# Limiting how many row scatters run at once on the gpsimd queue, and moving the first expert group's row load, hidden, down and send steps later in unit 3

A Trainium2 kernel in raw Bass, reviewed for correctness before it was run.

## The reference

~~~python
import numpy as np
import jax
import jax.numpy as jnp
def _softmax(x, axis=-1):
    return jax.nn.softmax(x, axis=axis)
def _gelu(x):
    return jax.nn.gelu(x, approximate=True)
def _silu(x):
    return jax.nn.silu(x)
def _sigmoid(x):
    return jax.nn.sigmoid(x)
def _layernorm(x, axis=-1, eps=1e-05):
    m = jnp.mean(x, axis=axis, keepdims=True)
    v = jnp.var(x, axis=axis, keepdims=True)
    return (x - m) / jnp.sqrt(v + eps)
def _scatter_add(tgt, idx, src, axis=0):
    return tgt.at[idx].add(src)
def _segment_sum(src, seg, n):
    return jax.ops.segment_sum(src, seg, n)
kernel_name = 'mk_prb_d1_jaxref_r8_dca872'
def setup_inputs(seed: int=0):
    np.random.seed(seed)
    _w = jnp.asarray
    def _L0_attn_setup():
        import jax, jax.numpy as jnp
        import numpy as np
        EMB = 128
        HEADS = 16
        HEAD_SIZE = EMB // HEADS
        B, T = (2, 256)
        key = jax.random.key(seed)
        k1, k2, k3 = jax.random.split(key, 3)
        x = jax.random.normal(k1, (B, T, EMB), dtype=jnp.float32)
        w_qkv = jax.random.normal(k2, (EMB, 3 * EMB), dtype=jnp.float32) * EMB ** (-0.5)
        w_proj = jax.random.normal(k3, (EMB, EMB), dtype=jnp.float32) * EMB ** (-0.5)
        b_proj = jnp.zeros((EMB,), dtype=jnp.float32)
        return {'x': x, 'w_qkv': w_qkv, 'w_proj': w_proj, 'b_proj': b_proj}
    _L0_attn_in = _L0_attn_setup()
    def _L0_ffn_setup():
        import jax, jax.numpy as jnp
        import numpy as np
        HIDDEN = 128
        INTER = 512
        N_EXPERTS = 8
        TOP_K = 2
        INIT_STD = 0.02
        key = jax.random.key(seed)
        ks = jax.random.split(key, 6)
        x = jax.random.normal(ks[0], (2, 128, HIDDEN), dtype=jnp.float32)
        Wg = jax.random.normal(ks[1], (N_EXPERTS, HIDDEN), dtype=jnp.float32) * INIT_STD
        W1 = jax.random.normal(ks[2], (N_EXPERTS, HIDDEN, INTER), dtype=jnp.float32) * INIT_STD
        b1 = jnp.zeros((N_EXPERTS, INTER), dtype=jnp.float32)
        W2 = jax.random.normal(ks[3], (N_EXPERTS, INTER, HIDDEN), dtype=jnp.float32) * INIT_STD
        b2 = jnp.zeros((N_EXPERTS, HIDDEN), dtype=jnp.float32)
        return {'x': x, 'Wg': Wg, 'W1': W1, 'b1': b1, 'W2': W2, 'b2': b2}
    _L0_ffn_in = _L0_ffn_setup()
    _d = {'L0_attn_x': _L0_attn_in['x'], 'L0_attn_w_qkv': _L0_attn_in['w_qkv'], 'L0_attn_w_proj': _L0_attn_in['w_proj'], 'L0_attn_b_proj': _L0_attn_in['b_proj'], 'L0_ffn_Wg': _L0_ffn_in['Wg'], 'L0_ffn_W1': _L0_ffn_in['W1'], 'L0_ffn_b1': _L0_ffn_in['b1'], 'L0_ffn_W2': _L0_ffn_in['W2'], 'L0_ffn_b2': _L0_ffn_in['b2']}
    _x0 = _d['L0_attn_x']
    _d['L0_attn_x'] = jax.random.normal(jax.random.fold_in(jax.random.key(seed), 1), (4, 1024, 128), dtype=_x0.dtype)
    del _x0
    return _d
def reference(L0_attn_x, L0_attn_w_qkv, L0_attn_w_proj, L0_attn_b_proj, L0_ffn_Wg, L0_ffn_W1, L0_ffn_b1, L0_ffn_W2, L0_ffn_b2):
    def _L0_attn_ref(x, w_qkv, w_proj, b_proj):
        import jax, jax.numpy as jnp
        import numpy as np
        EMB = 128
        HEADS = 16
        HEAD_SIZE = EMB // HEADS
        B, T = (2, 256)
        Bb, Tt, C = x.shape
        qkv = x @ w_qkv
        q, k, v = jnp.split(qkv, 3, axis=-1)
        q = q.reshape(Bb, Tt, HEADS, HEAD_SIZE).transpose(0, 2, 1, 3)
        k = k.reshape(Bb, Tt, HEADS, HEAD_SIZE).transpose(0, 2, 1, 3)
        v = v.reshape(Bb, Tt, HEADS, HEAD_SIZE).transpose(0, 2, 1, 3)
        scale = HEAD_SIZE ** (-0.5)
        wei = jnp.einsum('bhqd,bhkd->bhqk', q, k) * scale
        causal = jnp.tril(jnp.ones((Tt, Tt), dtype=bool))
        wei = jnp.where(causal, wei, -jnp.inf)
        wei = jax.nn.softmax(wei, axis=-1)
        out = jnp.einsum('bhqk,bhkd->bhqd', wei, v)
        out = out.transpose(0, 2, 1, 3).reshape(Bb, Tt, C)
        out = out @ w_proj + b_proj
        return out
    def _L0_ffn_ref(x, Wg, W1, b1, W2, b2):
        import jax, jax.numpy as jnp
        import numpy as np
        HIDDEN = 128
        INTER = 512
        N_EXPERTS = 8
        TOP_K = 2
        INIT_STD = 0.02
        orig_shape = x.shape
        xt = x.reshape(-1, HIDDEN)
        T = xt.shape[0]
        logits = xt @ Wg.T
        topk_logits, topk_idx = jax.lax.top_k(logits, TOP_K)
        w = jax.nn.softmax(topk_logits, axis=-1)
        rows = jnp.arange(T)[:, None]
        gates = jnp.zeros((T, N_EXPERTS), xt.dtype).at[rows, topk_idx].add(w)
        h = jnp.einsum('th,ehi->tei', xt, W1) + b1
        h = jax.nn.gelu(h, approximate=False)
        o = jnp.einsum('tei,eih->teh', h, W2) + b2
        y = jnp.einsum('te,teh->th', gates, o)
        return y.reshape(orig_shape)
    x = L0_attn_x
    xn = _layernorm(x, axis=-1)
    x = x + _L0_attn_ref(xn, L0_attn_w_qkv, L0_attn_w_proj, L0_attn_b_proj) + _L0_ffn_ref(xn, L0_ffn_Wg, L0_ffn_W1, L0_ffn_b1, L0_ffn_W2, L0_ffn_b2)
    return x
_drawn_inputs = setup_inputs
def setup_inputs(seed=0):
    import zlib
    import numpy as np
    out = dict(_drawn_inputs(seed))
    spreads = {'L0_attn_b_proj': (0.0, 0.1), 'L0_ffn_b1': (0.0, 0.483), 'L0_ffn_b2': (0.0, 0.1)}
    factors = {}
    for name, (base, spread) in spreads.items():
        noise = np.random.default_rng([zlib.crc32(name.encode()), seed]).standard_normal(out[name].shape)
        drawn = base * np.exp(spread * noise) if base else spread * noise
        out[name] = jnp.asarray(drawn.astype(out[name].dtype))
    for name, factor in factors.items():
        out[name] = (out[name] * factor).astype(out[name].dtype)
    return out
~~~

## The kernel before

This version passed the check below.

Parts that the change does not touch are left out, as marked.

~~~python
from contextlib import ExitStack
import concourse.bass as bass
import numpy as np
from concourse import mybir
F32 = mybir.dt.float32
F32R = mybir.dt.float32r
BF16 = mybir.dt.bfloat16
I32 = mybir.dt.int32
ACT = mybir.ActivationFunctionType
ALU = mybir.AluOpType
AX = mybir.AxisListType
B, T, C = 4, 1024, 128
TOK = B * T
P = 128
NT = TOK // P
TPB = T // P
H, D = 16, 8
HG = 4
G4 = H // HG
UNITS = B * G4
E, I = 8, 512
CH = I // P
W = 512
EPS = 1e-5
SCALE = float(D) ** -0.5
LOW = -3.0e38
MASKED = -1.0e30
BK = 256
TOPK = 2
NBLK = (TOPK * TOK - E) // BK + E
GB = 4
FILL = 384
SLOTS = NBLK * BK
XW = C + 1
SPARE = 6
BACK = TOPK * TOK + SPARE * P
THR = TOK // BK
VD = D + 1
VPAD = 32
K_ID, K_MASK, K_U, K_ONE = 0, P, P + W, 2 * P + W
K_RANK = 3 * P + W
K_THR = K_RANK + E
K_LOWER = K_THR + THR
K_BLK = K_LOWER + E * E
K_DEST = K_BLK + NBLK
CONSTS = K_DEST + TOPK * NT + SPARE
SUB = []
for c_, j_ in ((0, 0), (1, 0), (1, 4)):
    if c_ and not j_:
        SUB += [(1, [(j, W, W, 0)]) for j in range(4)]
    else:
        SUB += [(c_, [(j_, P * j_, W, 0)]), (c_, [(j_ + 1, P * j_ + P, 3 * P, 0), (j_ + 3, P * j_ + 3 * P, P, 3 * P)]),
                (c_, [(j_ + 2, P * j_ + 2 * P, 2 * P, 0)])]
NS = len(SUB)
COLS = [sum(x[2] for x in pieces) for c, pieces in SUB]
DIAG = [s for s, (c, pieces) in enumerate(SUB) if pieces[0][1] == P * pieces[0][0]]
SECOND = 3
MAXES = [[(0, 0, P, 0), (2, 0, 3 * P, 0)], [(3, 0, W, 0)], [(1, 0, 2 * P, 0), (5, W, 2 * P, 0)]] + \
        [[(i, 0, W, 1)] for i in range(4, TPB)] + [[(4, W, P, 0), (6, W, 3 * P, 0)], [(7, W, W, 0)]]
NM = HG * len(MAXES)
HALF_M = HG * 3
EARLY_M = 18
FFN_UNIT = list(range(3, UNITS - 1))
GROUP_OF = {u: f for f, u in enumerate(FFN_UNIT)}
NGRP = len(FFN_UNIT)
FIRST = [NBLK * f // NGRP for f in range(NGRP + 1)]
VG_TILES = [[TPB * b + t for t in x] for b in range(B) for x in ((0, 1, 2), (3, 4, 5), (6, 7))]
NORM_TILES = [range(0, 4), range(4, 8)] + [range(TPB * b, TPB * b + TPB) for b in range(1, B)]
PIECES = 13
CLEAR_FROM, CLEAR_UNTIL = (1, 0), (3, SECOND)
SCATTER_FROM, SCATTER_STEPS = 9, 20
VECTOR_NORMS = 3
BESIDE_M = 3
ROUTE = 12
def scatters_in(n, s):
    return CLEAR_FROM <= (n, s) < CLEAR_UNTIL
def blocks_of(f):
    return range(FIRST[f], FIRST[f + 1])
def uses(f, i):
    return sum(FIRST[g + 1] - FIRST[g] > i for g in range(f + 1))
def user_before(f, i):
    for g in range(f - 1, -1, -1):
        if FIRST[g + 1] - FIRST[g] > i:
            return g, FIRST[g] + i
    return None
def sent(lane, f):
    return len(range(lane, BK // P * FIRST[f], SPARE))
def half_of(f, i):
    return [b for b in blocks_of(f) if (b - FIRST[f]) // 2 == i]
def maxima():
    return [("max", n, m) for n in range(UNITS) for m in range(NM)]
def with_negations(group):
    return list(group) + [("negate", x[1], int(x[2] == NM - 1)) for x in group if x[2] in (HALF_M - 1, NM - 1)]
def setup_parts():
    parts = [("stats", 0), ("stats", 1), ("weights",), ("norm", 0), ("norm", 1), ("warm", -1, -3, 11)]
    parts += [("xt", 0), ("warm", -1, -2, 3), ("xt", 1)]
    parts += [("qk", 0, j, c) for c in range(2) for j in range(2)]
    parts += [("relay", 0)] + [("fetch", e) for e in range(E)] + [("relay", 1)]
    parts += [("vg", 0), ("stats", 2), ("vg", 1), ("vg", 2), ("stats", 3), ("norm", 2), ("norm", 3)]
    parts.append(("warm", -1, 0, 6))
    early = maxima()[:EARLY_M]
    for i, x in enumerate(early):
        parts.extend(AHEAD.get(i, []))
        parts.extend(with_negations([x]))
        if i + 1 == HALF_M + 1:
            parts.append(("rows", 0, 0))
    parts.extend(AHEAD[EARLY_M])
    return parts
AHEAD = {0: [("xt", 2)], 2: [("xt", 3)], 4: [("stats", 4), ("norm", 4), ("vg", 3)], 6: [("vg", 4)], 7: [("vg", 5)],
         8: [("xt", 4)], 10: [("xt", 5)], 12: [("vg", 6)], 13: [("vg", 7)], 14: [("vg", 8)], 16: [("xt", 6)],
         EARLY_M: [("xt", 7), ("vg", 9), ("vg", 10), ("vg", 11)]}
BESIDE = {
# ... lines 113 to 123 left out
}
def row_phase(n, s, maxima):
    low, high = [x for x in maxima if x[2] % HG < 2], [x for x in maxima if x[2] % HG >= 2]
    first = [(low, 1), (high, 0)] if len(low) >= len(high) else [(high, 0), (low, 1)]
    parts = []
    for beside, half in first:
        parts += beside[:1] + [("scores", n, s, half)] + beside[1:]
    return parts
def counts(n):
    if n in GROUP_OF and GROUP_OF[n] > 0:
        rest = NM - BESIDE_M * len(blocks_of(GROUP_OF[n]))
        return [rest * (i + 1) // NS - rest * i // NS for i in range(NS)]
    first = [9, 9] if n == 0 else [5, 4]
    rest = 0 if n == UNITS - 1 else 27 - (BESIDE_M * len(blocks_of(0)) if n == FFN_UNIT[0] else 0)
    return first + [rest * (i + 1) // 8 - rest * i // 8 for i in range(8)]
def unit_parts(n, stream):
    parts, f, nf = [], GROUP_OF.get(n), GROUP_OF.get(n + 1)
    late_rows = []
    def take(count):
        group = with_negations([next(stream) for _ in range(count)])
        late_rows.extend(("rows",) + x[1:] for x in group if x[0] == "negate")
        return group
    def late_values():
        if n > 0:
            parts.extend([("values", n - 1, NS - 1), ("evacuate", n - 1, 1)])
    if n >= 1 and n + 2 < UNITS:
        parts.append(("relay", n + 2))
    if f:
        for b in blocks_of(f):
            parts.append(("hidden", f, b))
            if b - FIRST[f] == 1:
                late_values()
            parts.extend(take(BESIDE_M))
        if f + 1 < NGRP:
            parts.append(("load_up", f + 1))
    subs = [(b, u) for b in blocks_of(f) for u in range(BK // P)] if f is not None else []
    step_of = [6, 6, 7, 7, 8, 8] if f == 0 else list(range(2, 8)) if len(subs) == 6 else list(range(1, 9))
    for s in range(NS):
        due, late_rows[:] = list(late_rows), []
        group = take(counts(n)[s])
        parts.append(("step", n, s))
        only = [x for x in group if x[0] == "max"]
        parts.extend(row_phase(n, s, only[:4]))
        parts.extend(x for x in group if x not in only[:4])
        if s == 0 and not f:
            late_values()
        if nf and s in (8, 9):
            parts.append(("rows_in", nf, s - 8))
        if s > 0:
            parts.append(("values", n, s - 1))
        parts.extend(due)
        parts.extend(BESIDE.get((n, s), []))
        if s == 1 and n > 0:
            parts.append(("turn", n - 1, 1))
        parts.extend(("send", f) + x for x, at in zip(subs, step_of) if at == s - 1)
        parts.extend(("down", f) + x for x, at in zip(subs, step_of) if at == s)
        if s == SECOND:
            parts.append(("evacuate", n, 0))
        if s == 3 and n % G4 == 0 and n > 0:
            parts.append(("columns", n // G4 - 1, 1))
        if s == 5:
            parts.append(("turn", n, 0))
        if s in (4, 6) and (n == 6 or (n % G4 == 0 and n > G4)):
            parts.append(("project", 0 if n == 6 else n // G4 - 1, s // 2 - 2))
        if s in (2, 3, 4, 5) and n % G4 == 1 and n // G4 + 1 < B:
            parts.append(("qk", n // G4 + 1, s % 2, s // 2 - 1))
        if s == 7 and n % G4 == G4 - 1:
            parts.append(("columns", n // G4, 0))
        if s == NS - 1 and n == UNITS - 1:
            parts.append(("project", B - 1, 0))
        if (n, s) in ((2, 3), (2, 7)):
            parts.append(("load_up", 0) if s == 3 else ("load_down", 0))
        if f == 0 and s == 2:
            parts.append(("load_rows", 0))
        if f == 0 and s in (3, 5, 7, 8):
            parts.append(("reload", (3, 5, 7, 8).index(s)))
        if f == 0 and s in (4, 5):
            parts.append(("rows_in", 0, s - 4))
        if f == 0 and s == 5:
            for b in blocks_of(0):
                parts.append(("hidden", 0, b))
                parts.extend(take(BESIDE_M))
            parts.append(("load_up", 1))
        if s == (9 if f == 0 else 8) and f is not None and f + 1 < NGRP:
            parts.append(("load_down", f + 1))
        if nf and s == 6:
            parts.append(("load_rows", nf))
        step = NS * n + s - SCATTER_FROM
        if 0 <= step < SCATTER_STEPS:
            parts.extend([("scatter", 0, 0)] * (TOPK * NT * (step + 1) // SCATTER_STEPS - TOPK * NT * step // SCATTER_STEPS))
        if n == UNITS - 1 and s in (0, 2):
            parts.extend(("fetch_back", b) for b in range(B) if (b > 0) == (s > 0))
        if n == UNITS - 1 and s in (2, 4, 6, 8):
            b = (2, 4, 6, 8).index(s)
            parts.append(("combine", b))
            if b < B - 1:
                parts.append(("store", b, 0))
    parts.extend(late_rows)
    return parts
def aim(n, s):
    if (n, s) == (0, 0):
        return 0
    return 2900 if n in GROUP_OF else 3300 if n == UNITS - 1 else 4000
def array_use(part):
    what = part[0]
    if what == "scores":
        return COLS[part[2]] // 2
    if what == "values":
        return 4 * COLS[part[2]]
    if what == "max":
        return W // 4
    return {"turn": 1024, "xt": 1024, "columns": 1024, "rows_in": 1024, "project": 2048, "down": 2048, "rows": 256,
            "qk": 3 * W, "vg": 9 * (C + E), "hidden": 12 * BK}.get(what, 0)
def fill(parts):
    out = []
    for i, x in enumerate(parts):
        if x[0] != "step":
            out.append(x)
            continue
        end = next((j for j in range(i + 1, len(parts)) if parts[j][0] == "step" or parts[j][0] == "hidden"), len(parts))
        n, s = x[1:]
        short = aim(n, s) - sum(array_use(y) for y in parts[i:end])
# ... lines 246 to 248 left out
def schedule():
# ... lines 250 to 256 left out
    parts = fill(parts)
    scatters = iter([(t, k) for k in range(TOPK) for t in range(NT)])
    return [("scatter",) + next(scatters) if x[0] == "scatter" else x for x in parts]
SCHED = schedule()
FREES = {"xt": "D", "qk": "D", "vg": "A", "max": "D", "prefix": "D", "rows": "A", "turn": "D", "columns": "A",
         "project": "D", "rows_in": "D", "down": "D"}
AUX = [x for x in SCHED if x[0] in FREES]
AUXI = {x: i for i, x in enumerate(AUX)}
NEXT_AUX = {x: next((y for y in SCHED[i:] if y[0] in FREES), None) for i, x in enumerate(SCHED) if x[0] == "warm"}
D_AFTER = {x: sum(FREES[y[0]] == "D" for y in AUX[:i + 1]) for i, x in enumerate(AUX)}
A_AFTER = {x: sum(FREES[y[0]] == "A" for y in AUX[:i + 1]) for i, x in enumerate(AUX)}
PAIRS = [x for x in SCHED if x[0] in ("scores", "hidden")]
PAIRI = {x: i for i, x in enumerate(PAIRS)}
HIGH = {x: i for i, x in enumerate(x for x in SCHED if x[0] in ("xt", "qk", "rows_in"))}
NORMS = {x: i for i, x in enumerate(x for x in SCHED if x[0] == "norm")}
STATS = {x: i for i, x in enumerate(x for x in SCHED if x[0] == "stats")}
XT = {x: i for i, x in enumerate(x for x in SCHED if x[0] == "xt")}
VALS = {x: i for i, x in enumerate(x for x in SCHED if x[0] == "values")}
EVAC = {x: i for i, x in enumerate(x for x in SCHED if x[0] == "evacuate")}
SELS = {x: i for i, x in enumerate(x for x in SCHED if x[0] == "scores" and x[2] in DIAG and not scatters_in(*x[1:3]))}
CLEARS = {x: i for i, x in enumerate(x for x in SCHED if x[0] == "scores" and x[2] in DIAG and scatters_in(*x[1:3]))}
TURNS = {x: i for i, x in enumerate(x for x in SCHED if x[0] == "turn")}
PROJ = {x: i for i, x in enumerate(x for x in SCHED if x[0] == "project")}
ROWS = {x: i for i, x in enumerate(x for x in SCHED if x[0] == "rows")}
RELAYS = [x for x in SCHED if x[0] == "relay"]
LAST_MAX = {(n, c): max(D_AFTER["max", n, m] for m in (range(HALF_M) if c == 0 else range(HALF_M, NM)))
            for n in range(UNITS) for c in range(2)}
PACED = {x: [y for y in SCHED[:i] if y[0] == "scores"][-1] for i, x in enumerate(SCHED)
         if x[0] == "scatter" and any(y[0] == "scores" for y in SCHED[:i])}
def both(table, n, s):
    return max(table["scores", n, s, half] for half in range(2)) + 1
# ... lines 288 to 294 left out
def bcast(ap, n):
    return ap.unsqueeze(len(ap.shape)).to_broadcast([*ap.shape, n])
def mid(ap, n):
    return ap.unsqueeze(1).to_broadcast([ap.shape[0], n, ap.shape[1]])
def layer_kernel(nc, x, w_qkv, w_proj, b_proj, Wg, W1, b1, W2, b2, consts, out):
    ctx = ExitStack()
    with ctx:
        def sb(name, shape, dt=F32):
            return ctx.enter_context(nc.sbuf_tensor(name, shape, dt))
        def sem(name):
            return ctx.enter_context(nc.semaphore(name))
# ... lines 306 to 310 left out
        blk_no = cst[0:1, K_BLK:K_BLK + NBLK]
        dest = [cst[:, K_DEST + NT * k:K_DEST + NT * k + NT] for k in range(TOPK)]
        spare = cst[:, K_DEST + TOPK * NT:K_DEST + TOPK * NT + SPARE]
        wall = sb("wall", [P, 3 * C + E])
        wh, wl = sb("wh", [P, 3 * C + E], F32R), sb("wl", [P, 3 * C + E], F32R)
        wp = sb("wp", [P, C])
        smallT, b2sum = sb("smallT", [P, 72]), sb("b2sum", [P, C])
        b1T, wgT = smallT[:, 0:32], smallT[:, 64:72]
        xrow = sb("xrow", [P, NT, XW])
        xn = xrow[:, :, 0:C]
        xh, xl = sb("xh", [P, TOK], F32R), sb("xl", [P, TOK], F32R)
# ... lines 322 to 325 left out
        zero = cmask[:, 0:C]
        v = sb("v", [P, NT * H * VD + VPAD])
        probs = sb("probs", [P, 2, HG, W])
        maxes, mrow = sb("maxes", [P, TPB, 2, HG]), sb("mrow", [P, 4, HG])
# ... lines 330 to 341 left out
        eb = sb("eb", [1, NBLK], I32)
        r12, posi = (wall[:, TOPK * NT * i:TOPK * NT * (i + 1)].rearrange("p (k t) -> p k t", k=TOPK) for i in range(2))
        posi = posi.bitcast(I32)
        w1_in = hid[:, :, :, :].rearrange("p a b c -> p (a b c)").rearrange("p (e i) -> p e i", i=I)
# ... lines 346 to 352 left out
        def gtile(i):
            return tmp[:, i * NT * E:(i + 1) * NT * E].rearrange("p (t e) -> p t e", e=E)
        norms = tmp[:, 6 * NT * E:]
        stats, meanvar = (norms[:, a * NT:(a + k) * NT].rearrange("p (t s) -> p t s", s=k) for a, k in ((0, 6), (6, 2)))
        rstd, veps = norms[:, 8 * NT:9 * NT], norms[:, 9 * NT:10 * NT]
        logits, eq, first1, rest, first2, slotv = (gtile(i) for i in range(6))
        scan = [attnT[:, 416 * i:416 * i + 416].rearrange("p (t e) -> p t e", e=E) for i in range(2)]
# ... lines 360 to 367 left out
        sc = [ctx.enter_context(nc.psum_tensor(f"sc{i}", [P, 2, W], F32)) for i in range(2)]
        aux = [ctx.enter_context(nc.psum_tensor(f"aux{i}", [P, W], F32)) for i in range(3)]
        ov = ctx.enter_context(nc.psum_tensor("ov", [P, W], F32))
        w1_scr = nc.dram_tensor("w1_scr", [E, P, 2 * I], F32, kind="Internal").ap()
        b1_scr = nc.dram_tensor("b1_scr", [P, E, CH], F32, kind="Internal").ap()
        b2_scr = nc.dram_tensor("b2_scr", [E, C], F32, kind="Internal").ap()
        xs = nc.dram_tensor("xs", [SLOTS, XW], F32, kind="Internal").ap()
        ys = nc.dram_tensor("ys", [BACK, C], F32, kind="Internal").ap()
        x_v = x.rearrange("b (t p) c -> p b t c", p=P)
        out_v = out.rearrange("b (t p) c -> p b t c", p=P)
        x_loaded = [sem(f"x_loaded{i}") for i in range(len(NORM_TILES))]
        c_loaded, s_loaded, w_loaded = sem("c_loaded"), sem("s_loaded"), sem("w_loaded")
        w1_loaded, p_loaded, b_stored, xs_zero = sem("w1_loaded"), sem("p_loaded"), sem("b_stored"), sem("xs_zero")
        b_loaded, b_summed = sem("b_loaded"), sem("b_summed")
        chain, small_zero, smallT_ready, smallT_done = sem("chain"), sem("small_zero"), sem("smallT_ready"), sem("smallT_done")
        pchain, mv_ready, rstd_ready = sem("pchain"), sem("mv_ready"), sem("rstd_ready")
        xn_ready = [sem(f"xn_ready{i}") for i in range(len(NORM_TILES))]
        wall_ready, wh_done, wl_done = sem("wall_ready"), sem("wh_done"), sem("wl_done")
        w1h_done, w1l_done, w1_stored = sem("w1h_done"), sem("w1l_done"), sem("w1_stored")
        zeroed, zrow_zero, v_ones = sem("zeroed"), sem("zrow_zero"), sem("v_ones")
        cnt_ready, dlt_ready, ex_ready, slots_ready = sem("cnt_ready"), sem("dlt_ready"), sem("ex_ready"), sem("slots_ready")
        scattered, reloaded, gathered = sem("scattered"), [sem(f"reloaded{b}") for b in range(B)], [sem(f"gathered{b}") for b in range(B)]
        relayed = [sem(f"relayed{i}") for i in range(3)]
        aux_ready, aux_d, aux_a, high_done = sem("aux_ready"), sem("aux_d"), sem("aux_a"), sem("high_done")
# ... lines 392 to 405 left out
        def _(sp):
            for i, tiles in enumerate(NORM_TILES):
                t0, m = tiles[0], len(tiles)
                sp.dma_start(xn[:, t0:t0 + m, :], x_v[:, t0 // TPB, t0 % TPB:t0 % TPB + m]).then_inc(x_loaded[i], 16)
                if i == 1:
# ... lines 411 to 417 left out
            for part in SCHED:
                what = part[0]
                if what == "relay":
                    n = part[1]
                    i, rows = n % 3, slice(32 * (n % G4), 32 * (n % G4) + 32)
                    if n < 3:
                        sp.wait_ge(zeroed, 7)
                    else:
                        sp.wait_ge(sc_ready, both(PAIRI, n - 3, NS - 1))
                    if n % G4 == 0:
# ... lines 428 to 460 left out
                elif what == "reload":
                    b = part[1]
                    if b == 0:
                        sp.wait_ge(scattered, 16 * TOPK * NT)
                    sp.dma_start(res[:, TPB * b:TPB * b + TPB, :], x_v[:, b]).then_inc(reloaded[b], 16)
                elif what == "load_rows":
                    f = part[1]
                    if f == 0:
                        sp.wait_ge(scattered, 16 * TOPK * NT)
                    else:
                        sp.wait_ge(aux_ready, AUXI["rows_in", f - 1, 1] + 1)
                        sp.wait_ge(back_ready, f)
                    sp.dma_start(xsin[:, 0:2 * len(blocks_of(f)), :],
                                 xs[BK * FIRST[f]:BK * FIRST[f + 1]].rearrange("(t p) c -> p t c", p=P)) \
                        .then_inc(rows_loaded, 16)
# ... lines 476 to 509 left out
                elif what == "store":
                    b, c = part[1:]
                    tiles = range(TPB) if b < B - 1 else range(4 * c, 4 * c + 4)
                    if b < B - 1:
                        sp.wait_ge(comb2_done, b + 1)
                    else:
                        sp.wait_ge(aux_d, D_AFTER["project", b, c])
                    t0, m = tiles[0], len(tiles)
                    sp.dma_start(out_v[:, b, t0:t0 + m], res[:, TPB * b + t0:TPB * b + t0 + m, :]).then_inc(stored, 16)
            sp.wait_ge(stored, 16 * (B + 1))
        @block.gpsimd
        def _(pool):
# ... lines 522 to 529 left out
            for part in SCHED:
                what = part[0]
                if what == "stats":
                    i = part[1]
                    t = slice(NORM_TILES[i][0], NORM_TILES[i][-1] + 1)
                    pool.wait_ge(mv_ready, i + 1)
                    nc.gpsimd.tensor_scalar(veps[:, t], meanvar[:, t, 1], EPS, None, ALU.add).then_inc(pchain, 1)
                    chains += 1
                    pool.wait_ge(pchain, chains)
                    nc.gpsimd.tensor_tensor(rstd[:, t], veps[:, t], half_[:, 0:len(NORM_TILES[i])], ALU.pow) \
                        .then_inc(rstd_ready, 1)
                elif what == "norm" and part[1] >= VECTOR_NORMS:
                    i = part[1]
                    pool.wait_ge(rstd_ready, i + 1)
                    for t in NORM_TILES[i]:
                        last_ = nc.gpsimd.tensor_scalar(xn[:, t, :], xn[:, t, :], meanvar[:, t, 0:1], rstd[:, t:t + 1],
                                                        ALU.subtract, ALU.mult)
                        if t % 4 == 3:
                            last_.then_inc(xn_ready[i], 1)
                elif what == "weights":
                    pool.wait_ge(wh_done, 1)
                    nc.gpsimd.tensor_tensor(wl[:, :], wall[:, :], wh[:, :].bitcast(F32), ALU.subtract).then_inc(wl_done, 1)
                    pool.wait_ge(b_loaded, 32)
                    nc.gpsimd.tensor_tensor(b2s, b2s, bps, ALU.add).then_inc(b_summed, 1)
                    nc.gpsimd.memset(zrow[:, :, 0:C], 0.0).then_inc(zrow_zero, 1)
                    pool.wait_ge(c_loaded, 16)
                    nc.gpsimd.tensor_copy(zrow[:, :, C], spare).then_inc(dest_set, 1)
                    nc.gpsimd.tensor_copy(xrow[:, :, C], dest[0]).then_inc(dest_set, 1)
                elif what == "w1":
                    e = part[1]
                    pool.wait_ge(w1h_done, e + 1)
                    nc.gpsimd.tensor_tensor(w1b[e % GB][:, 1, :], w1_in[:, e, :], w1b[e % GB][:, 0, :].bitcast(F32),
                                            ALU.subtract).then_inc(w1l_done, 1)
                elif what == "scatter":
                    t, k = part[1:]
                    if part in PACED:
                        pool.wait_ge(sc_done, PAIRI[PACED[part]] + 1)
                    if (t, k) == (0, 0):
                        pool.wait_ge(slots_ready, 1)
                        for i, tiles in enumerate(NORM_TILES):
                            pool.wait_ge(xn_ready[i], len(tiles) // 4)
                        pool.wait_ge(xs_zero, 16 * PIECES)
                    if (t, k) == (0, 1):
                        pool.wait_ge(scattered, 16 * NT)
                        nc.gpsimd.tensor_copy(xrow[:, :, C], dest[1]).then_inc(dest_set, 1)
                        pool.wait_ge(dest_set, 3)
                    nc.gpsimd.indirect_dma_start(
                        out=xs[:, :], out_offset=bass.IndirectOffsetOnAxis(ap=posi[:, k, t:t + 1], axis=0),
                        in_=xrow[:, t, :], in_offset=None).then_inc(scattered, 16)
                elif part in SELS:
                    s, half = part[2:]
                    pool.wait_ge(sc_done, PAIRI[part] + 1)
                    for _, _, _, at in SUB[s][1]:
                        block_ = probs[:, s % 2, 2 * half:2 * half + 2, at:at + P]
                        last_ = nc.gpsimd.affine_select(out=block_, in_=block_, compare_op=ALU.is_ge, fill=0.0, base=0,
                                                        pattern=[[0, 2], [1, P]], channel_multiplier=-1)
                    last_.then_inc(sel_done, 1)
                elif what == "rows_in" and part[2] == 1:
                    f = part[1]
                    subs = BK // P * len(blocks_of(f))
                    pool.wait_ge(rows_loaded, 16 * (f + 1))
                    nc.gpsimd.tensor_copy(back[:, f % 2, 0:subs], xsin[:, 0:subs, C]).then_inc(back_ready, 1)
                elif what == "send":
                    f, b, u = part[1:]
                    i = BK // P * (b - FIRST[f]) + u
                    pool.wait_ge(back_ready, f + 1)
                    pool.wait_ge(aux_d, D_AFTER["down", f, b, u])
                    lane, turn_ = (BK // P * b + u) % SPARE, (BK // P * b + u) // SPARE
                    wait(pool, returned[lane], 16 * turn_)
                    nc.gpsimd.indirect_dma_start(
                        out=ys[:, :], out_offset=bass.IndirectOffsetOnAxis(ap=back[:, f % 2, i:i + 1], axis=0),
                        in_=ysb[:, i, :], in_offset=None).then_inc(returned[lane], 16)
        @block.scalar
        def _(act):
            act.dma_start(cst[:, :], consts).then_inc(c_loaded, 16)
            act.wait_ge(small_zero, 1)
            act.dma_start(small[0:32, :], b1.rearrange("e (c p) -> (e c) p", p=P)).then_inc(s_loaded, 16)
            act.dma_start(small[64:72, :], Wg).then_inc(s_loaded, 16)
            act.wait_ge(zeroed, 1)
            one = kT[0][:, 0:1].bitcast(F32)
            nc.scalar.copy(v[:, :], one.to_broadcast([P, NT * H * VD + VPAD])).then_inc(v_ones, 1)
            for part in SCHED:
                what = part[0]
# ... lines 613 to 631 left out
                elif what == "vg":
                    tiles = VG_TILES[part[1]]
                    t0, m = tiles[0], len(tiles)
                    act.wait_ge(aux_ready, AUXI[part] + 1)
                    if t0 == 0:
# ... lines 637 to 651 left out
                elif what == "rows":
                    act.wait_ge(aux_ready, AUXI[part] + 1)
                    i = ROWS[part]
                    for c in range(2):
                        before = sum(1 for x, k in ROWS.items() if k < i and x[2] == c)
                        wait(act, rows_set[c], 16 * before)
                    nc.scalar.copy(mT[:, :].bitcast(F32R), bank(part)[:, 0:P]).then_inc(aux_a, 1)
# ... lines 659 to 668 left out
                elif what == "hidden":
# ... lines 670 to 673 left out
                    if user_before(f, i):
                        act.wait_ge(aux_ready, AUXI[("down",) + user_before(f, i) + (1,)] + 1)
                    else:
                        act.wait_ge(w1l_done, E)
                    for ch in range(CH):
# ... lines 679 to 682 left out
                elif what == "evacuate":
                    n, c = part[1:]
                    act.wait_ge(pv_done, VALS["values", n, SECOND - 1 if c == 0 else NS - 1] + 1)
                    if (n, c) == (0, 0):
                        act.wait_ge(b_summed, 1)
                    if ("turn", n - 1, c) in TURNS:
                        act.wait_ge(aux_ready, AUXI["turn", n - 1, c] + 1)
                    nc.scalar.copy(ot[:, c, :], ov[:, :]).then_inc(ot_evac, 1)
                elif what == "rows_in":
                    f, i = part[1:]
                    cols = BK * len(half_of(f, i))
                    act.wait_ge(aux_ready, AUXI[part] + 1)
                    if f > 0:
# ... lines 696 to 702 left out
        def _(pe):
            def aux_free(part):
                i = AUXI[part] - 3
                if i >= 0:
                    if FREES[AUX[i][0]] == "D":
                        pe.wait_ge(aux_d, D_AFTER[AUX[i]])
                    else:
                        pe.wait_ge(aux_a, A_AFTER[AUX[i]])
            def split_product(out_, wh_, wl_, mh, ml):
# ... lines 712 to 721 left out
            for part in SCHED:
# ... lines 723 to 777 left out
                elif what == "values":
                    n, s = part[1:]
                    c, pieces = SUB[s]
                    if pieces[0][0] == 0 and ("evacuate", n - 1 + c, 1 - c) in EVAC:
                        pe.wait_ge(ot_evac, EVAC["evacuate", n - 1 + c, 1 - c] + 1)
                    if s in DIAG and scatters_in(n, s):
                        pe.wait_ge(cleared, both(CLEARS, n, s))
                    elif s in DIAG:
                        pe.wait_ge(sel_done, both(SELS, n, s))
                    else:
                        pe.wait_ge(sc_done, both(PAIRI, n, s))
                    for j, q, cols, at in pieces:
# ... lines 790 to 795 left out
                elif what == "warm":
                    unit = NEXT_AUX[part]
                    if unit:
                        aux_free(unit)
                        src = kT[0] if part[2] < 0 else wh
                        if part[2] == -3:
                            pe.wait_ge(zeroed, 1)
# ... lines 803 to 817 left out
                elif what == "project":
# ... lines 819 to 826 left out
                    last_.then_inc(aux_ready, 1)
                elif what == "rows_in":
                    f, i = part[1:]
                    pe.wait_ge(rows_loaded, 16 * (f + 1))
                    for t in range(BK // P * len(half_of(f, i))):
                        last_ = nc.tensor.transpose(bank(part)[:, P * t:P * t + P], xsin[:, GB * i + t, 0:C], ident)
                    last_.then_inc(aux_ready, 1)
                elif what == "hidden":
# ... lines 835 to 837 left out
                    pe.wait_ge(up_loaded[i], 16 * uses(f, i))
                    pe.wait_ge(aux_d, D_AFTER["rows_in", f, i // 2])
                    cols = slice(BK * i, BK * i + BK)
                    for ch in range(CH):
# ... lines 842 to 855 left out
        def _(dve):
# ... lines 857 to 861 left out
            def best(top, rank, values_):
                link(nc.vector.reduce_max(top, values_, axis=AX.X))
                link(nc.vector.tensor_tensor(eq, values_, bcast(top, E), ALU.is_equal))
                link(nc.vector.tensor_tensor(eq, eq, mid(rank8, NT), ALU.mult))
                link(nc.vector.reduce_max(rank, eq, axis=AX.X))
            def route(step):
                pre, tot = cnts[:, 0:E], cnts[:, E:2 * E]
                if step == 0:
                    dve.wait_ge(aux_a, A_AFTER["vg", len(VG_TILES) - 1])
                    nc.vector.memset(scan[0], 0.0)
                    link(nc.vector.memset(scan[1], 0.0))
# ... lines 873 to 880 left out
                elif step == 4:
                    link(nc.vector.tensor_tensor(first2, eq, bcast(c2, E), ALU.is_equal))
                    nc.vector.tensor_tensor(dlt, top2, top1, ALU.subtract).then_inc(dlt_ready, 1)
                    sel = scan[0][:, 17:17 + NT, :]
                    link(nc.vector.tensor_tensor(sel, first1, first2, ALU.add))
                    nc.vector.reduce_sum(cnt8, sel.rearrange("p t e -> p e t"), axis=AX.X).then_inc(cnt_ready, 1)
# ... lines 887 to 896 left out
                elif step in (6, 7, 8):
                    for i in ((0, 1), (2, 3), (4,))[step - 6]:
                        src, dst, d = scan[i % 2], scan[1 - i % 2], 2 ** i
                        link(nc.vector.tensor_tensor(dst[:, 16:16 + NT, :], src[:, 16:16 + NT, :],
                                                     src[:, 16 - d:16 - d + NT, :], ALU.add))
                    if step == 8:
                        link(nc.vector.tensor_tensor(slotv, scan[1][:, 16:16 + NT, :], mid(basep, NT), ALU.add))
                elif step in (9, 10):
                    link(nc.vector.tensor_tensor(eq, (first1, first2)[step - 9], slotv, ALU.mult))
                    link(nc.vector.reduce_sum(pos, eq, axis=AX.X))
                    link(nc.vector.tensor_copy(posi[:, step - 9, :], pos))
                else:
                    link(nc.vector.tensor_tensor(ebc, bcast(blk_no, E), mid(cuminc[0:1, :], NBLK), ALU.is_ge))
                    link(nc.vector.reduce_sum(ebf, ebc, axis=AX.X))
# ... lines 911 to 919 left out
            def negated_maxima(n, c):
                i = 2 * n + c
                dve.wait_ge(aux_d, LAST_MAX[n, c])
                wait(dve, aux_ready, AUXI["rows", n, 0] + 1 if c else (AUXI["rows", n - 1, 1] + 1 if n else 0))
                nc.vector.reduce_max(mrow[:, :, :], maxes[:, 4 * c:4 * c + 4].rearrange("p t s h -> p t h s"),
                                     axis=AX.X).then_inc(mrow_done, 1)
# ... lines 926 to 933 left out
            for part in SCHED:
# ... lines 935 to 944 left out
                elif what == "weights":
# ... lines 946 to 951 left out
                    nc.vector.tensor_copy(wall[:, 3 * C:3 * C + E], wgT).then_inc(wall_ready, 1)
                elif what == "norm" and part[1] < VECTOR_NORMS:
                    i = part[1]
                    dve.wait_ge(mv_ready, i + 1)
# ... lines 956 to 968 left out
                elif what == "max":
# ... lines 970 to 973 left out
                    for i, _, cols, slot in MAXES[s]:
                        dst, src = maxes[:, i, slot, h:h + 1], bank(part)[:, at:at + cols]
                        if slot:
                            last_ = nc.vector.reduce_max(dst, src, axis=AX.X)
                        else:
                            last_ = nc.vector.tensor_tensor_reduce(out=junk[:, AUXI[part] % 3, at:at + cols], in0=src,
                                                                   in1=cmask[:, W - cols:W], scale=1.0, scalar=LOW,
# ... lines 981 to 1006 left out
                elif what == "project":
# ... lines 1008 to 1013 left out
                    nc.vector.tensor_tensor(dst, bank(part)[:, :].rearrange("p (t c) -> p t c", c=C), dst,
                                            ALU.add).then_inc(aux_d, 1)
                elif what == "rows_in":
                    f, i = part[1:]
                    cols = BK * len(half_of(f, i))
                    low_part(part, xsl[:, W * i:W * i + cols], xsh[:, W * i:W * i + cols], cols)
                elif what == "down":
# ... lines 1021 to 1043 left out
_INS = ["L0_attn_x", "L0_attn_w_qkv", "L0_attn_w_proj", "L0_attn_b_proj", "L0_ffn_Wg", "L0_ffn_W1", "L0_ffn_b1",
# ... lines 1045 to 1059 left out
def kernel(**inputs):
# ... lines 1061 to 1064 left out
    for name in _INS:
        a = np.ascontiguousarray(inputs[name])
        arrays[f"in_{name}"] = a
        args.append(nc.dram_tensor(f"in_{name}", a.shape, mybir.dt.from_np(a.dtype), kind="ExternalInput").ap())
    arrays["shape_consts"] = shape_constants()
    args.append(nc.dram_tensor("shape_consts", (P, CONSTS), F32, kind="ExternalInput").ap())
    args.append(nc.dram_tensor("out_0", (B, T, C), F32, kind="ExternalOutput").ap())
# ... lines 1072 to 1075 left out
~~~

## The change

The change caps the token-row scatters into `xs` at two under way. Each scatter first waits until the scatters more than one before it have been counted on `scattered`. Because paced scatters may finish later, the first FFN group's work in unit 3 moves back by one step: `load_rows`, `rows_in`, `hidden`, `down` and `send`. This gives the row load more slack before the array needs it.

~~~diff
--- before.py
+++ after.py
@@ -68,8 +68,9 @@
 NORM_TILES = [range(0, 4), range(4, 8)] + [range(TPB * b, TPB * b + TPB) for b in range(1, B)]
 PIECES = 13
 CLEAR_FROM, CLEAR_UNTIL = (1, 0), (3, SECOND)
 SCATTER_FROM, SCATTER_STEPS = 9, 20
+UNDER_WAY = 2
 VECTOR_NORMS = 3
 BESIDE_M = 3
 ROUTE = 12
 def scatters_in(n, s):
@@ -156,9 +157,9 @@
             parts.extend(take(BESIDE_M))
         if f + 1 < NGRP:
             parts.append(("load_up", f + 1))
     subs = [(b, u) for b in blocks_of(f) for u in range(BK // P)] if f is not None else []
-    step_of = [6, 6, 7, 7, 8, 8] if f == 0 else list(range(2, 8)) if len(subs) == 6 else list(range(1, 9))
+    step_of = [7, 7, 8, 8, 9, 9] if f == 0 else list(range(2, 8)) if len(subs) == 6 else list(range(1, 9))
     for s in range(NS):
         due, late_rows[:] = list(late_rows), []
         group = take(counts(n)[s])
         parts.append(("step", n, s))
@@ -192,15 +193,15 @@
         if s == NS - 1 and n == UNITS - 1:
             parts.append(("project", B - 1, 0))
         if (n, s) in ((2, 3), (2, 7)):
             parts.append(("load_up", 0) if s == 3 else ("load_down", 0))
-        if f == 0 and s == 2:
+        if f == 0 and s == 3:
             parts.append(("load_rows", 0))
         if f == 0 and s in (3, 5, 7, 8):
             parts.append(("reload", (3, 5, 7, 8).index(s)))
-        if f == 0 and s in (4, 5):
-            parts.append(("rows_in", 0, s - 4))
-        if f == 0 and s == 5:
+        if f == 0 and s in (5, 6):
+            parts.append(("rows_in", 0, s - 5))
+        if f == 0 and s == 6:
             for b in blocks_of(0):
                 parts.append(("hidden", 0, b))
                 parts.extend(take(BESIDE_M))
             parts.append(("load_up", 1))
@@ -572,8 +573,10 @@
                     if (t, k) == (0, 1):
                         pool.wait_ge(scattered, 16 * NT)
                         nc.gpsimd.tensor_copy(xrow[:, :, C], dest[1]).then_inc(dest_set, 1)
                         pool.wait_ge(dest_set, 3)
+                    if NT * k + t >= UNDER_WAY:
+                        pool.wait_ge(scattered, 16 * (NT * k + t - UNDER_WAY + 1))
                     nc.gpsimd.indirect_dma_start(
                         out=xs[:, :], out_offset=bass.IndirectOffsetOnAxis(ap=posi[:, k, t:t + 1], axis=0),
                         in_=xrow[:, t, :], in_offset=None).then_inc(scattered, 16)
                 elif part in SELS:
~~~

## The check

The check is the build for the chip, then a run in the instruction-level simulator with its race detector on. The run must end, and the outputs must be finite and agree with the reference within bounds. The ways it can end:

A. it passes
B. a data race: two accesses to the same memory (SBUF, PSUM or DRAM) that nothing orders, a PSUM bank conflict among them
C. a semaphore race: a wait that different increments can meet, or an increment or clear that is not ordered with a wait and can change what the wait sees
D. deadlock or hang: instructions wait on each other for ever, whether the build finds the cycle, the simulator stops, or the run times out
E. NaN or inf turns up in an output or on the way
F. wrong values: finite, but they differ from the reference by more than the check allows
G. a read of memory that was never written or still holds another tile's data, or an access out of bounds
H. the build refuses the kernel: no space, an operand or instruction that the hardware rules do not allow, or a check of the builder such as low-precision accumulation
I. the chip stops the program with an error

## The review, before the run

**1. The new wait on `scattered` (least trusted).** Every scatter ends in `.then_inc(scattered, 16)` on this one semaphore. Let q = NT*k + t.
- At q = 2 the wait is `16 * (2 - 2 + 1)` = 16, with scatters 0 and 1 both issued and worth 32 together.
- In general the wait asks for 16(q-1) out of 16q possible. It can be met by scatter q-2 finishing, by scatter q-1 finishing first, or by a mix of their partial counts.
- Nothing orders the two. Both come from gpsimd, but the Trainium skill's page "DMA: Bandwidth & Descriptors" says that DMAs through one queue are not ordered in completion. It also says that two DMAs in flight must not share a semaphore when an intermediate count is awaited.

The old waits on `scattered` ask for everything issued so far: `16 * NT` at (0,1), and `16 * TOPK * NT` on SP. The rest of the visible kernel also avoids partial counts. It has `x_loaded[i]`, `relayed[i]`, `reloaded[b]`, `gathered[b]`, and `returned[lane]` with one send in flight per lane. The new wait protects no data, but it is still a wait that different increments can meet. It is first reached around the start of unit 1.

**2. Sends of group 0.** NBLK = 8184//256 + 8 = 39 and NGRP = 12, so FIRST[1] = 3 and group 0 has six subs.
- The new list is `[7, 7, 8, 8, 9, 9]`. A send is emitted when `at == s - 1`.
- SUB has 3 + 4 + 3 = 10 entries, so s ends at 9 and `at == 9` would need s = 10.
- The downs of block 2 are emitted at s = 9. Their two sends are not emitted anywhere in `unit_parts`.
- Those subs have numbers 4 and 5, which are lanes 4 and 5 with turn 0. In group 1, sub 10 uses lane 4 with turn 1, and `wait(pool, returned[lane], 16 * turn_)` asks for 16 on a lane that has received nothing.
- The count of 16 on that lane is never reached: gpsimd stands still in unit 4, and the selections and `back_ready` stop with it. This is a certain hang if the run gets that far. It lies well after the scatters.

**3. Scatter data.** The second pass rewrites `xrow[:, :, C]` only after the full `16 * NT` wait, and its scatters wait for `dest_set` 3. At q = 32 the extra wait of 16*31 is already covered. SP's load of `xs` still waits for all 64 scatters. Safe.

**4. Throttle and deadlock.** The added wait depends only on earlier DMAs of the same stream. `PACED` waits only on earlier scores. No cycle comes from the throttle itself.

**5. Moved loads and buffers.**
- `load_rows` 0 at s = 3 precedes `rows_in` at s = 5 and 6. `hidden` follows `rows_in` (0,1) within s = 6.
- `load_rows` 1, also at s = 6, comes later in the list and waits for `rows_in` (0,1) on `aux_ready`, and for `back_ready`. `xsin` is not overwritten early.
- `rows_in` of group 1 at s = 8 and 9 comes after all of `hidden` 0.
- `load_down` 1 at s = 9 is listed after the last down.

**6. PSUM and the aux ring.** `AUXI`, `D_AFTER` and `A_AFTER` are rebuilt from SCHED, so the three aux banks keep their order. The downs at s = 9 are ordinary ring users.

**7. Maxima.** The `take(BESIDE_M)` calls move with `hidden` and still total nine, so the stream is neither exhausted nor left over.

**8. Shapes, dtypes, numerics.** No operand or arithmetic changes. If the missing sends did not hang, `ys` rows would be missing for block 2.

Two faults stand. The partial-count wait is reached first in time. The lost sends decide the result if the detector accepts that wait or reports only after the run.

Chances: A 1%, B 1%, C 54%, D 41%, E 0.5%, F 1%, G 1%, H 0.5%, I 0%.

Forecast: C.

## The result

The version failed with a semaphore race.

~~~text
SemaphoreRace: Pool (I-1730) waits for semaphore $139 scattered >= 16, which can be met by Pool (I-1722) (incremented it to 16) and also by Pool (I-1726) (incremented it to 32): on hardware the wait may pass after either.
~~~

## The repair

A later version passed the same check. Against the failing version:

~~~diff
--- before.py
+++ after.py
@@ -63,19 +63,19 @@
 FFN_UNIT = list(range(3, UNITS - 1))
 GROUP_OF = {u: f for f, u in enumerate(FFN_UNIT)}
 NGRP = len(FFN_UNIT)
 FIRST = [NBLK * f // NGRP for f in range(NGRP + 1)]
 VG_TILES = [[TPB * b + t for t in x] for b in range(B) for x in ((0, 1, 2), (3, 4, 5), (6, 7))]
 NORM_TILES = [range(0, 4), range(4, 8)] + [range(TPB * b, TPB * b + TPB) for b in range(1, B)]
 PIECES = 13
 CLEAR_FROM, CLEAR_UNTIL = (1, 0), (3, SECOND)
 SCATTER_FROM, SCATTER_STEPS = 9, 20
-UNDER_WAY = 2
+BURST = 5
 VECTOR_NORMS = 3
 BESIDE_M = 3
 ROUTE = 12
 def scatters_in(n, s):
     return CLEAR_FROM <= (n, s) < CLEAR_UNTIL
 def blocks_of(f):
     return range(FIRST[f], FIRST[f + 1])
 def uses(f, i):
     return sum(FIRST[g + 1] - FIRST[g] > i for g in range(f + 1))
@@ -152,19 +152,19 @@
     if f:
         for b in blocks_of(f):
             parts.append(("hidden", f, b))
             if b - FIRST[f] == 1:
                 late_values()
             parts.extend(take(BESIDE_M))
         if f + 1 < NGRP:
             parts.append(("load_up", f + 1))
     subs = [(b, u) for b in blocks_of(f) for u in range(BK // P)] if f is not None else []
-    step_of = [7, 7, 8, 8, 9, 9] if f == 0 else list(range(2, 8)) if len(subs) == 6 else list(range(1, 9))
+    step_of = [7, 7, 7, 8, 8, 8] if f == 0 else list(range(2, 8)) if len(subs) == 6 else list(range(1, 9))
     for s in range(NS):
         due, late_rows[:] = list(late_rows), []
         group = take(counts(n)[s])
         parts.append(("step", n, s))
         only = [x for x in group if x[0] == "max"]
         parts.extend(row_phase(n, s, only[:4]))
         parts.extend(x for x in group if x not in only[:4])
         if s == 0 and not f:
             late_values()
@@ -568,20 +568,20 @@
                     if (t, k) == (0, 0):
                         pool.wait_ge(slots_ready, 1)
                         for i, tiles in enumerate(NORM_TILES):
                             pool.wait_ge(xn_ready[i], len(tiles) // 4)
                         pool.wait_ge(xs_zero, 16 * PIECES)
                     if (t, k) == (0, 1):
                         pool.wait_ge(scattered, 16 * NT)
                         nc.gpsimd.tensor_copy(xrow[:, :, C], dest[1]).then_inc(dest_set, 1)
                         pool.wait_ge(dest_set, 3)
-                    if NT * k + t >= UNDER_WAY:
-                        pool.wait_ge(scattered, 16 * (NT * k + t - UNDER_WAY + 1))
+                    if (NT * k + t) % BURST == 0 and NT * k + t > 0:
+                        pool.wait_ge(scattered, 16 * (NT * k + t))
                     nc.gpsimd.indirect_dma_start(
                         out=xs[:, :], out_offset=bass.IndirectOffsetOnAxis(ap=posi[:, k, t:t + 1], axis=0),
                         in_=xrow[:, t, :], in_offset=None).then_inc(scattered, 16)
                 elif part in SELS:
                     s, half = part[2:]
                     pool.wait_ge(sc_done, PAIRI[part] + 1)
                     for _, _, _, at in SUB[s][1]:
                         block_ = probs[:, s % 2, 2 * half:2 * half + 2, at:at + P]
                         last_ = nc.gpsimd.affine_select(out=block_, in_=block_, compare_op=ALU.is_ge, fill=0.0, base=0,
~~~

## Which parts matter

Each of these was run through the same check:

- only the part of the repair at lines 161 to 161 (from `step_of = [7, 7, 8, 8, 9, 9] if f == 0 else list(range(2, 8)) if len(s`) of the failing version: failed with a semaphore race, as before
- the repair without its part at lines 161 to 161 (from `step_of = [7, 7, 8, 8, 9, 9] if f == 0 else list(range(2, 8)) if len(s`) of the failing version: deadlocked ("DeadlockException: Deadlock detected! / simulate(): machine quiescent with 6 timeline(s) still parked — deadlock: /   core 0 I-10945: parked on SemWait { wait: SyncWait { sync_type: semaphore, id: 182, ant_name: Some("returned4"), wait_mode: sem_ge_imm, wait_value: Some(16), wait_reg: None }, receive_overhead_ns: 11 }")

## Why

**The lines that cause the report.** Each scatter ends in `.then_inc(scattered, 16)`, all on one semaphore. The change puts a wait in front of each scatter from the third on:

`if NT * k + t >= UNDER_WAY:`
`pool.wait_ge(scattered, 16 * (NT * k + t - UNDER_WAY + 1))`

Number the scatters q = NT*k + t. With `UNDER_WAY = 2` the first such wait stands before q = 2 and asks for 16 * (2 - 2 + 1) = 16. By then scatters 0 and 1 have both been issued, worth 32 together, and no earlier wait requires either to have finished.

The tool says that I-1730 waits for `scattered >= 16`. It names I-1722, which brings the count to 16, and I-1726, which brings it to 32. By those values they are scatters 0 and 1.

The wait was meant to say "scatter 0 is done". If scatter 1 finishes first, or each finishes in part, the count can reach 16 without that being true. The same holds at later trips, save q = 32 and q = 33, whose counts the full wait at (0,1) already covers: the wait asks for 16(q-1) out of 16q issued, so up to 16 increments are left open and the semaphore cannot say whose. The tool shows only the first of these.

**What removes it.** The repair replaces the sliding cap by bursts:

`if (NT * k + t) % BURST == 0 and NT * k + t > 0:`
`pool.wait_ge(scattered, 16 * (NT * k + t))`

At q = 5 this asks for 80, and five scatters worth 16 each have been issued. Every such wait asks for all that has been issued, so it passes only when every scatter before it has finished. That is a cure, because the wait now means one thing. The throttle changes with it: up to five scatters run together and then drain, in place of a window of two.

The wait at (0,1) on `16 * NT` and SP's wait on `16 * TOPK * NT` were already full totals.

**The second part.** The other line of the repair, `step_of = [7, 7, 7, 8, 8, 8]`, has nothing to do with the race. With that line alone, the check failed with the semaphore race as before.

It cures a separate fault that the race hid. The repair without it deadlocked on `returned4` with wait value 16:

- SUB has ten entries, so s ends at 9. A send is emitted when `at == s - 1`.
- With `[7, 7, 8, 8, 9, 9]` the last two subs have `at` = 9 and would need s = 10. Their downs are emitted at s = 9, but their sends never are.
- Group 0 holds blocks 0 to 2. The lost subs are block 2's, numbers 4 and 5, on lanes 4 and 5 with turn 0.
- These sends would have stood in unit 3, earlier in code order. In unit 4, block 5 with u = 0 is number 10: lane 4, turn 1. Its send waits for 16 on `returned[4]`.
- The holder would be the send of number 4, which does not exist in the program, so `returned[4]` never reaches 16.

In the repaired list the sends fall at s = 8 and s = 9, so all six are emitted.

**Lines not involved.** The moves of `load_rows`, `rows_in` and `hidden` in unit 3 stay as they are in the version that passes.

**Not settled.** No run shows whether a window of exactly two with a semaphore per slot would pass (not run). Nothing shown says whether either throttle makes the kernel faster.

## On a chip

The Trainium skill's "DMA: Bandwidth & Descriptors" says that DMAs on one queue are not ordered in completion and that a partial count on a shared semaphore does not tell which data landed, so on a chip the throttle could pass with scatter q-2 unfinished. By the code no data hangs on that wait, since the rewrite of `xrow[:, :, C]` and the load of `xs` wait for full totals; the harm would be a looser cap (not run on a chip). The two lost sends are another matter: by the code, a wait for 16 on `returned[4]` would never be met there too.

## The review in hindsight

The review was right in cause and letter. The deciding step was to set each wait against the amount issued: "the wait asks for 16(q-1) out of 16q possible", followed by the remark that nothing orders the two scatters. Comparing this with the old full-total waits showed why the earlier version was clean.

It also found the second fault by arithmetic on `at == s - 1`, down to sub 10 on lane 4 with turn 1. The run of the repair without the `step_of` line parked on `returned4` at 16, which agrees with that lane and value. Putting the two faults in time order then chose between C and D.

One phrase is loose rather than wrong: it says the wait is first reached "around the start of unit 1". With `SCATTER_FROM, SCATTER_STEPS = 9, 20`, step 0 is unit 0, s = 9, and 64 * 1 // 20 = 3 scatters are emitted there. Scatter 2 and its wait therefore stand, in schedule order, in the last step of unit 0. This does not alter the forecast.

## What to carry to other kernels

When a change adds a wait on a semaphore that several DMAs raise, write down the amount issued before the wait and the amount it asks for. If it asks for less than was issued, but more than earlier waits have secured, while more than one DMA may be open, the wait has no single meaning. Ask for the whole total, as the repair did, and check that any later DMA on the semaphore is issued behind a wait for that total; or follow the skill page and give each slot in flight its own semaphore. When steps of a schedule are moved later, check that every follower emitted at an offset (`at == s - 1` here) still falls inside the loop. A fault reported first can hide another, so keep tracing after the first one is found.
